# A change to a kernel

A Trainium2 kernel in raw Bass. Each change is traced through the code before it is run; then its result is given, and at the end why.

## The inputs

From the reference program:

~~~python
kernel_name = 'mk_xattn_seq_d2_seqx_r4_96f1b7'
~~~

The reference program's inputs, by name, type and shape:

~~~text
x: float32 [8, 256, 256]
ctx_1024: float32 [8, 256, 256]
L0_xattn_mmha_wq: float32 [256, 256]
L0_xattn_mmha_wq_b: float32 [256]
L0_xattn_mmha_wk: float32 [256, 256]
L0_xattn_mmha_wk_b: float32 [256]
L0_xattn_mmha_wv: float32 [256, 256]
L0_xattn_mmha_wv_b: float32 [256]
L0_xattn_mmha_wo: float32 [256, 256]
L0_xattn_mmha_wo_b: float32 [256]
L0_xattn_mha_wq: float32 [256, 256]
L0_xattn_mha_wq_b: float32 [256]
L0_xattn_mha_wk: float32 [256, 256]
L0_xattn_mha_wk_b: float32 [256]
L0_xattn_mha_wv: float32 [256, 256]
L0_xattn_mha_wv_b: float32 [256]
L0_xattn_mha_wo: float32 [256, 256]
L0_xattn_mha_wo_b: float32 [256]
L0_xattn_ln1_g: float32 [256]
L0_xattn_ln1_b: float32 [256]
L0_xattn_ln2_g: float32 [256]
L0_xattn_ln2_b: float32 [256]
L0_xattn_ln3_g: float32 [256]
L0_xattn_ln3_b: float32 [256]
L0_xattn_ffn_w1: float32 [256, 1024]
L0_xattn_ffn_b1: float32 [1024]
L0_xattn_ffn_w2: float32 [1024, 256]
L0_xattn_ffn_b2: float32 [256]
L1_xattn_sa_wq: float32 [256, 256]
L1_xattn_sa_bq: float32 [256]
L1_xattn_sa_wk: float32 [256, 256]
L1_xattn_sa_bk: float32 [256]
L1_xattn_sa_wv: float32 [256, 256]
L1_xattn_sa_bv: float32 [256]
L1_xattn_sa_wo: float32 [256, 256]
L1_xattn_sa_bo: float32 [256]
L1_xattn_ca_wq: float32 [256, 256]
L1_xattn_ca_bq: float32 [256]
L1_xattn_ca_wk: float32 [256, 256]
L1_xattn_ca_bk: float32 [256]
L1_xattn_ca_wv: float32 [256, 256]
L1_xattn_ca_bv: float32 [256]
L1_xattn_ca_wo: float32 [256, 256]
L1_xattn_ca_bo: float32 [256]
L1_xattn_ln1_g: float32 [256]
L1_xattn_ln1_b: float32 [256]
L1_xattn_ln2_g: float32 [256]
L1_xattn_ln2_b: float32 [256]
L1_xattn_ln3_g: float32 [256]
L1_xattn_ln3_b: float32 [256]
L1_xattn_router_w: float32 [256, 8]
L1_xattn_router_b: float32 [8]
L1_xattn_e_w1: float32 [8, 256, 1024]
L1_xattn_e_b1: float32 [8, 1024]
L1_xattn_e_w2: float32 [8, 1024, 256]
L1_xattn_e_b2: float32 [8, 256]
~~~

## The kernel

This version passes the check below. Parts that the changes do not touch are left out, as marked.

~~~python
from contextlib import ExitStack
import numpy as np
import concourse.bass as bass
from concourse import mybir
F32 = mybir.dt.float32
F32R = mybir.dt.float32r
BF16 = mybir.dt.bfloat16
U32 = mybir.dt.uint32
I32 = mybir.dt.int32
ALU = mybir.AluOpType
ACT = mybir.ActivationFunctionType
AX_X = mybir.AxisListType.X
P = 128
B, S, D = 8, 256, 256
H, DK = 16, 16
FF, E = 1024, 8
TILES = S // P
KC = D // P
FC = FF // P
HPC = H // KC
CALLS = 4
NCALL = CALLS * B
ALL_TILES = B * TILES
EPS = 1e-5
SCALE = DK ** -0.5
MASKED = -1e30
GROUP = 256
GT = GROUP // P
# ... lines 29 to 31 left out
SLOT_TILES = (TOP * B * S + E * (GROUP - 1)) // GROUP
assert SLOT_TILES % 2 == 1
PAIRS = SLOT_TILES // 2
# ... lines 35 to 49 left out
PRE, POST = (0, 1, FFN), (3, FINAL)
# ... lines 51 to 154 left out
def build(nc, t, out):
    with ExitStack() as ctx:
        def sb(name, shape, dt=F32):
            return ctx.enter_context(nc.sbuf_tensor(name, shape, dt))
        x_rows = nc.dram_tensor("x_rows", [P * ALL_TILES + 2 * GROUP, D], F32).ap()
        slots_x = nc.dram_tensor("slots_x", [X_TILES * GROUP, ROW], F32).ap()
        ident = sb("ident", [P, P])
        minus_half = sb("minus_half", [P, TILES])
# ... lines 163 to 171 left out
def attention_part(nc, t, x_rows, slots_x, ident, minus_half, eps, w1, w2, w1_next, w2_next, b1_expert, tile_expert, tile_source):
    with ExitStack() as ctx:
        def sb(name, shape, dt=F32):
            return ctx.enter_context(nc.sbuf_tensor(name, shape, dt))
# ... lines 176 to 179 left out
        def sem(name):
            return ctx.enter_context(nc.semaphore(name))
# ... lines 182 to 185 left out
        columns = sb("columns", [P, 3 * CALLS * KC + FC + 2 * len(PRE) * KC])
# ... lines 187 to 200 left out
        shift = {k: of_row(3 + len(POST) + i) for i, k in enumerate(POST)}
# ... lines 202 to 213 left out
        (hT_ffn, f_lo), (hidden, hidden_lo) = both_kinds(ctx, nc, "hT_ffn_final", [P, KC, S]), both_kinds(ctx, nc, "hidden", [P, FC, S])
        hT_of = dict.fromkeys((FFN, FINAL), hT_ffn)
        f_hi, hidden_hi = sb("f_hi", [P, KC, S], F32R), sb("hidden_hi", [P, FC, S], F32R)
# ... lines 217 to 223 left out
        before = sb("before", [P, P], BF16)
        ones = sb("ones", [P, P], BF16)
        logits = sb("logits", [P, TILES, E])
        index = sb("index", [P, TILES, E], U32)
# ... lines 228 to 246 left out
        both = sb("both", [P, TILES * E], BF16)
# ... lines 248 to 258 left out
        stats, mean_var, var_eps, rstd, offset = ({k: sb(f"{name}_{k}", [P, TILES] + more) for k in uses} for name, more in (("stats", [6]), ("mean_var", [2]), ("var_eps", []), ("rstd", []), ("offset", [])))
# ... lines 260 to 280 left out
        var_ready = sem("var_ready")
        rstd_ready = sem("rstd_ready")
        h_ready = sem("h_ready")
        scaled = sem("scaled")
        gained = sem("gained")
# ... lines 286 to 322 left out
        gate = sem("scatter_gate")
# ... lines 324 to 336 left out
        def bank(kind, lane, arg, j=0):
# ... lines 338 to 463 left out
        def _(pool):
# ... lines 465 to 471 left out
            def inverse_root(lane, stage):
                k = use(stage)
                pool.wait_ge(var_ready, nth("ln", lane, stage))
                other = norm_before(lane, stage)
# ... lines 476 to 512 left out
            def add_bias(lane, stage):
                if lane == 0 and stage == 0:
                    pool.wait_ge(loaded_row, 16)
                if lane == 0 and stage in loaded_bo:
                    pool.wait_ge(loaded_bo[stage], 16)
                pool.wait_ge(work_full, filled("T", lane, stage))
                pool.tensor_tensor(x[lane], x[lane], bo[stage].unsqueeze(1).to_broadcast([P, TILES, D]), ALU.add).then_inc(x_biased, 1)
            def split_rest(kind, rest, part, rest_ready, ready):
                def step(lane, c):
                    pool.wait_ge(rest_ready, nth(kind, lane, c))
                    pool.sem_inc(gate, 1)
                    pool.tensor_copy(part[1][:], rest[:]).then_inc(ready[1], 1)
                    pool.drain()
                    pool.tensor_tensor(part[2][:], rest[:], part[1][:], ALU.subtract).then_inc(ready[2], 1)
# ... lines 527 to 548 left out
        def _(pe):
# ... lines 550 to 574 left out
            def pair_products(dst, lhs, rhs, first, end):
                for m, (a, b) in enumerate(((0, 0), (1, 0), (0, 1))):
                    last = pe.matmul(dst, lhs[a], rhs[b], start=first and m == 0, stop=end and m == 2)
                return last
# ... lines 579 to 693 left out
            def turn(lane, c):
                n = CALL[c, lane]
                if n == NCALL - 1:
                    idle_at_end(lane, WARM_TURN)
                pe.wait_ge(u_ready, 2 * n + 2)
                for qt in range(TILES):
                    dst = take("turn", lane, c, qt)
                    for g in range(H // 4):
                        last = pe.transpose(dst[:, g * P:(g + 1) * P], u[:, g, qt * P:(qt + 1) * P], ident[:])
                    last.then_inc(work_full, 1)
# ... lines 704 to 747 left out
            def up(lane, j):
                if j == 0:
                    if lane == 0:
                        pe.wait_ge(w_low, FC)
                    pe.wait_ge(hT_ready, halved(lane, FFN))
                dst = take("up", lane, j)
                for m in range(2):
                    f = 2 * j + m
                    for k in range(KC):
                        last = pair_products(dst[:, m * S:(m + 1) * S], [w[:, k, f * P:(f + 1) * P] for w in (w1_hi, w1_lo)], [r[:, k, :] for r in (f_hi, f_lo)], k == 0, k == KC - 1)
                last.then_inc(work_full, 1)
            def down(lane, i):
                pe.wait_ge(hidden_ready, nth("up", lane, FC // 2 - 1))
                dst = take("down", lane, i)
                for f in range(FC):
                    last = pair_products(dst[:, 0:D], [part[:, f, i * P:(i + 1) * P] for part in (hidden_hi, hidden_lo)], [w[:, f, :] for w in (w2_hi, w2_lo)], f == 0, f == FC - 1)
                last.then_inc(work_full, 1)
# ... lines 765 to 769 left out
        def _(act):
# ... lines 771 to 802 left out
            def scale(lane, stage):
# ... lines 804 to 813 left out
            def first_part(kind, dst, bias, ready, stacked):
                def step(lane, c):
                    n = CALL[c, lane]
                    if n > 0:
                        act.wait_ge(stacked[(n - 1) % 3], STACKED * ((n - 1) // 3 + 1))
                    act.wait_ge(work_full, filled(kind, lane, c))
                    for half in range(KC):
                        last = act.activation(dst[:, half, :], bank(kind, lane, c)[:, half * S:(half + 1) * S], ACT.Identity, bias=bias[c][:, half:half + 1])
                    last.then_inc(ready, 1)
                    if kind == "q" and n < ACT_STACKS:
                        stack_q(n)
# ... lines 825 to 831 left out
            def ones_rows(i):
                act.activation(k_stack[i][PRODUCT_ROWS:SCORE_ROWS].rearrange("p h s -> p (h s)"), ident[PRODUCT_ROWS:SCORE_ROWS, 0:1].to_broadcast([SHIFT_PARTS, H * S]), ACT.Identity, bias=1.0).then_inc(ones_made, 1)
            def shift_T(lane, c):
                act.wait_ge(work_full, filled("shift", lane, c))
                act.activation(neg_max_T[0][:], bank("shift", lane, c)[0:H, 0:S], ACT.Copy).then_inc(shift_T_ready[0], 1)
            def values(lane, c):
# ... lines 838 to 842 left out
                act.sem_inc(v_ready, 1)
# ... lines 844 to 850 left out
            def out_T(lane, c):
# ... lines 852 to 856 left out
                act.sem_inc(freed("out_T", lane, c), 1)
            def up(lane, j):
                if j == 0 and lane > 0:
                    act.wait_ge(work_full, filled("down", lane - 1, TILES - 1))
                act.wait_ge(work_full, filled("up", lane, j))
                for m in range(2):
                    f = 2 * j + m
                    act.activation(hidden[:, f, :], bank("up", lane, j)[:, m * S:(m + 1) * S], ACT.Relu, bias=b1[:, f:f + 1])
                act.drain()
                act.sem_inc(freed("up", lane, j), 1)
                act.activation(hidden_hi[:, 2 * j:2 * j + 2, :], hidden[:, 2 * j:2 * j + 2, :], ACT.Copy).then_inc(hidden_high, 1)
# ... lines 868 to 872 left out
            def exps(lane, arg):
# ... lines 874 to 879 left out
                act.activation(probs_of(n, hd)[:, 0:width], s2[hd % 2][:, 0:width], ACT.Exp, scale=SCALE).then_inc(probs_ready, 1)
            def share(lane, i):
# ... lines 882 to 890 left out
        def _(dve):
            def norm(lane, stage):
# ... lines 893 to 897 left out
                other = norm_before(lane, stage)
                if other:
                    dve.wait_ge(rstd_ready, nth("ln", *other))
# ... lines 901 to 906 left out
                dve.sem_inc(var_ready, 1)
# ... lines 908 to 911 left out
            def apply_norm(lane, stage):
# ... lines 913 to 919 left out
                dve.wait_ge(rstd_ready, nth("ln", lane, stage))
# ... lines 921 to 927 left out
            def rest(kind, first, dst, bias, first_ready, ready):
                def step(lane, c):
                    if lane == 0 and c == 0 and kind == "q":
                        dve.wait_ge(loaded_columns, 16)
                    dve.wait_ge(first_ready, nth(kind, lane, c))
                    for half in range(KC):
                        dve.scalar_tensor_tensor(out=dst[:, half, :], in0=bank(kind, lane, c)[:, half * S:(half + 1) * S], scalar=bias[c][:, half:half + 1],
                                                 in1=first[:, half, :], op0=ALU.add, op1=ALU.subtract)
                    dve.drain()
                    dve.sem_inc(ready, 1)
                    dve.sem_inc(freed(kind, lane, c), 1)
                return step
            def row_max(lane, arg):
# ... lines 941 to 944 left out
                if CAUSAL[c]:
                    dve.tensor_tensor_reduce(src[:, 0:S], src[:, 0:S], mask_qk[:].rearrange("p b s -> p (b s)"), -1.0, -MASKED, ALU.add, ALU.min, neg_max[:, 1, hd:hd + 1])
                    dve.tensor_tensor_reduce(src[:, S:S + P], src[:, S:S + P], mask_qk[:, 1, :], -1.0, -MASKED, ALU.add, ALU.min, neg_max[:, 0, hd:hd + 1]).then_inc(s1_free, 1)
                else:
                    dve.tensor_reduce(neg_max[:, :, hd], src[:].rearrange("p (t s) -> p t s", t=TILES), AX_X, ALU.max, negate=True).then_inc(s1_free, 1)
                if hd == H - 1:
                    dve.drain()
                    dve.sem_inc(maxima_ready, 1)
            def rest_of_shift(lane, c):
                dve.wait_ge(shift_T_ready[0], nth("shift", lane, c))
                dve.tensor_tensor(neg_max_T[1][:], bank("shift", lane, c)[0:H, 0:S], neg_max_T[0][:], ALU.subtract).then_inc(shift_T_ready[1], 1)
                dve.drain()
                dve.sem_inc(freed("shift", lane, c), 1)
            def normalise(lane, c):
                take_o(filled("out_T", lane, c))
                for qt in range(TILES):
                    dve.wait_ge(work_full, filled("turn", lane, c, qt))
# ... lines 962 to 964 left out
                    dve.tensor_tensor(o[:, qt, :].rearrange("p (h d) -> p h d", d=DK), src[:, :, 0:DK],
                                      inv_sum[:, qt, :].unsqueeze(2).to_broadcast([P, H, DK]), ALU.mult).then_inc(freed("turn", lane, c, qt), 1)
                dve.drain()
                dve.sem_inc(o_ready, 1)
            def attended(lane, c):
                dve.wait_ge(work_full, filled("wo", lane, c))
                dve.wait_ge(x_biased, nth("bias", lane, c))
                dve.tensor_tensor(x[lane], x[lane], bank("wo", lane, c)[:].rearrange("p (t d) -> p t d", t=TILES), ALU.add).then_inc(freed("wo", lane, c), 1)
                dve.drain()
            def fed_forward(lane, i):
                dve.wait_ge(work_full, filled("down", lane, i))
                dve.wait_ge(x_biased, nth("bias", lane, FFN))
                dve.tensor_tensor(x[lane][:, i, :], x[lane][:, i, :], bank("down", lane, i)[:, 0:D], ALU.add).then_inc(x_ready, 1)
                dve.drain()
                dve.sem_inc(freed("down", lane, i), 1)
# ... lines 980 to 983 left out
            def rest_of_rows(lane, stage):
# ... lines 985 to 990 left out
                else:
# ... lines 992 to 994 left out
                    dve.sem_inc(freed("T", lane, stage), 1)
# ... lines 996 to 1003 left out
            def rest_of_hidden(lane, j):
                dve.wait_ge(hidden_high, nth("up", lane, j))
                f = slice(2 * j, 2 * j + 2)
                dve.tensor_tensor(hidden_lo[:, f, :], hidden[:, f, :], hidden_hi[:, f, :].bitcast(F32), ALU.subtract).then_inc(hidden_ready, 1)
            def choose(lane, stage):
                dve.wait_ge(work_full, filled("router", lane, stage))
                src = bank("router", lane, stage)[:, 0:TILES * E].rearrange("p (t e) -> p t e", e=E)
                dve.tensor_tensor(logits[:], src, router_b.unsqueeze(1).to_broadcast([P, TILES, E]), ALU.add).then_inc(freed("router", lane, stage), 1)
# ... lines 1012 to 1015 left out
            def pick(lane, stage):
# ... lines 1017 to 1024 left out
                dve.tensor_tensor(both[:].rearrange("p (t e) -> p t e", e=E), chosen[:, 0], chosen[:, 1], ALU.add).then_inc(both_ready, 1)
                dve.tensor_tensor(gap[:], ordered, top[:, :, 0:1].to_broadcast([P, TILES, E]), ALU.subtract).then_inc(gaps_ready, 1)
                dve.tensor_copy(x_row[lane][:, :, EXPERT], index[:, :, 0])
            def share(lane, i):
                if i == 1:
# ... lines 1030 to 1034 left out
                    dve.scalar_tensor_tensor(out=ratio[:], in0=gap[:, :, 1], scalar=-1.0, in1=total[:], op0=ALU.add, op1=ALU.mult).then_inc(gaps_ready, 1)
# ... lines 1036 to 1066 left out
            def give_slots(lane, stage):
# ... lines 1068 to 1073 left out
                dve.sem_inc(freed("rank", lane, stage), 1)
# ... lines 1075 to 1090 left out
            run({"ln": others(norm), "apply": others(apply_norm), "q": rest("q", q_part[0], q_rest, bq, q_part_ready[0], q_rest_ready), "k": rest("k", k_part[0], k_rest, bk, k_part_ready[0], k_rest_ready),
                 "max": row_max, "shift": rest_of_shift, "turn": normalise, "wo": attended, "T": rest_of_rows, "split": split, "ctx": split_context, "up": rest_of_hidden, "halve": halve, "down": fed_forward, "router": choose, "pick": pick, "rank": give_slots, "place": place, "share": share}, LAG["vector"])
            tiles_of_experts()
def moe_part(nc, t, out, x_rows, slots_x, ident, minus_half, eps, w1_first, w2_first, w1_next, w2_next, b1, tile_expert, tile_source):
    with ExitStack() as ctx:
        def sb(name, shape, dt=F32):
            return ctx.enter_context(nc.sbuf_tensor(name, shape, dt))
        def two(name, shape, dt=F32):
            return [sb(f"{name}{i}", shape, dt) for i in range(2)]
        def sem(name):
# ... lines 1101 to 1106 stand in the diff
        w2_hi, w2_lo = two("e_w2_hi", [P, FC, D], F32R), two("e_w2_lo", [P, FC, D], F32R)
        b1_e = two("e_b1_", [P, FC + 1])
        b2_e = two("e_b2_", [P, D])
        rows = two("rows", [P, GT, D])
        about = two("about", [P, GT, ROW - D])
        rows_hi, rows_lo = two("rows_hi", [P, KC, GROUP], F32R), two("rows_lo", [P, KC, GROUP], F32R)
        hidden = sb("e_hidden", [P, FC, GROUP])
        hidden_hi, hidden_lo = two("e_hidden_hi", [P, FC, GROUP], F32R), two("e_hidden_lo", [P, FC, GROUP], F32R)
        result = two("result", [P, GT, D])
        token, token_next = two("token", [P, GT], U32), two("token_next", [P, GT], U32)
        chosen = two("e_chosen", [P, GT])
        share = two("share", [P, GT])
        z = [sb(f"z{b}", [P, TILES, D]) for b in range(B)]
        stats = [sb(f"e_stats{b}", [P, TILES, 6]) for b in range(B)]
        mean_var = sb("e_mean_var", [P, ALL_TILES, 2])
        var_eps, rstd, offset = (sb(name, [P, ALL_TILES]) for name in ("e_var_eps", "e_rstd", "e_offset"))
        bank = [ctx.enter_context(nc.psum_tensor(f"moe{i}", [P, 512], F32)) for i in range(8)]
        up_bank, down_bank, turn_bank = bank[0:4], bank[4:6], bank[6:8]
        x_tiles = slots_x.rearrange("(s g p) d -> p (s g) d", p=P, g=GT)
        x_by_element = x_rows[0:P * ALL_TILES, :].rearrange("(p m) d -> p m d", p=P)
        gate = sem("gate")
        norm_loaded = sem("norm_loaded")
        w1_loaded = [sem(f"w1_loaded{i}") for i in range(2)]
        w2_loaded = [sem(f"w2_loaded{i}") for i in range(2)]
        b2_loaded = [sem(f"b2_loaded{i}") for i in range(2)]
        rows_loaded = [sem(f"rows_loaded{i}") for i in range(2)]
        about_loaded = [sem(f"about_loaded{i}") for i in range(2)]
# ... lines 1134 to 1144 left out
        b1_loaded = [sem(f"b1_loaded{i}") for i in range(2)]
        down_full = sem("down_full")
        row_data_ready = sem("row_data_ready")
        row_data_taken = sem("row_data_taken")
        result_ready = sem("result_ready")
        added = [sem(f"added{i}") for i in range(2)]
# ... lines 1151 to 1162 stand in the diff
            def expert(s):
                return sp.value_load(tile_expert[0:1, bass.ds(s, 1)], min_val=0, max_val=E - 1)
            def source(s):
                return sp.value_load(tile_source[0:1, bass.ds(s, 1)], min_val=0, max_val=E * EXPERT_TILES)
            def fetch_first(e, i):
                sp.dma_start(w1[i][:], t["expert_w1"][:, bass.ds(e * KC, KC), :]).then_inc(w1_loaded[i], 16)
            def fetch_second(e, i):
                sp.dma_start(w2[i][:], t["expert_w2"][:, bass.ds(e * FC, FC), :]).then_inc(w2_loaded[i], 16)
            def fetch_bias(e, i):
                sp.dma_start(b2_e[i][:].unsqueeze(1), t["expert_b2"][bass.ds(e, 1), :].partition_broadcast(P)).then_inc(b2_loaded[i], 16)
            def fetch_rows(at, i):
                sp.dma_start(rows[i][:], x_tiles[:, bass.ds(at * GT, GT), 0:D]).then_inc(rows_loaded[i], 16)
            def fetch_about(at, i):
                sp.dma_start(about[i][:], x_tiles[:, bass.ds(at * GT, GT), D:ROW]).then_inc(about_loaded[i], 16)
            def fetch_first_bias(e, i):
                sp.dma_start(b1_e[i][:].unsqueeze(1), b1[:, bass.ds(e, 1), :]).then_inc(b1_loaded[i], 16)
            fetch_rows(0, 0)
            sp.sem_inc(w1_loaded[1], 16)
# ... lines 1181 to 1183 left out
            sp.sem_inc(w2_loaded[1], 16)
            sp.wait_ge(w1_lo_ready, QUARTERS)
# ... lines 1186 to 1188 left out
            sp.wait_ge(w2_lo_ready, QUARTERS)
# ... lines 1190 to 1194 left out
            sp.wait_ge(row_data_ready, 1)
            fetch_about(2 * EXPERT_TILES, 0)
            sp.wait_ge(hidden_ready, QUARTERS)
            fetch_first_bias(2, 0)
            def step(n, i, e, at):
                sp.wait_ge(rows_T_full, n + 1)
                fetch_rows(at, i)
                sp.wait_ge(w1_lo_ready, (n + 1) * QUARTERS)
                fetch_first(e, i)
                sp.wait_ge(w2_lo_ready, (n + 1) * QUARTERS)
                fetch_second(e, i)
                sp.wait_ge(row_data_ready, n + 1)
# ... lines 1207 to 1226 stand in the diff
                sp.wait_ge(added[i], ADDED * (PAIRS + 2 - i))
# ... lines 1228 to 1237 stand in the diff
            def add_rows(n, i, nth):
                pool.wait_ge(row_data_ready, n + 1)
                pool.wait_ge(result_ready, n + 1)
                pool.sem_inc(gate, 1)
                pool.tensor_tensor(result[i][:], result[i][:], share[i][:].unsqueeze(2).to_broadcast([P, GT, D]), ALU.mult)
                pool.drain()
                pool.wait_ge(added[1 - i], ADDED * nth)
                pool.sem_inc(gate, 1)
                pool.tensor_copy(token[i][:], token_next[i][:]).then_inc(row_data_taken, 1)
                pool.drain()
                for m in range(GT):
                    pool.indirect_dma_start(x_rows, bass.IndirectOffsetOnAxis(ap=token[i][:, m:m + 1], axis=0), result[i][:, m, :], None, compute_op=ALU.add).then_inc(added[i], 16)
            for i in range(2):
                pool.memset(result[i][:], 0.0)
                pool.iota(token[i][:], pattern=[[1, GT]], base=P * ALL_TILES + i * GROUP, channel_multiplier=GT)
            pool.drain()
            pool.sem_inc(row_data_taken, 1)
# ... lines 1255 to 1283 stand in the diff
                pe.wait_ge(rows_loaded[i], 16 * nth)
                for k in range(KC):
                    for m in range(GT):
                        last = pe.transpose(turn_bank[i][:, k * GROUP + m * P:k * GROUP + (m + 1) * P], rows[i][:, m, k * P:(k + 1) * P], ident[:])
                last.then_inc(rows_T_full, 1)
            def pair_products(dst, lhs, rhs, first, end):
# ... lines 1290 to 1301 stand in the diff
                        for k in range(KC):
# ... lines 1303 to 1316 stand in the diff
                    pe.transpose(down_bank[1][:, 0:P], ident[:], ident[:])
# ... lines 1318 to 1333 stand in the diff
                if q == 0 and nth is not None:
                    act.wait_ge(w1_loaded[i], 16 * nth)
                cols = slice(q * 2 * P, (q + 1) * 2 * P)
                act.activation(w1_hi[i][:, :, cols], w1[i][:, :, cols], ACT.Copy).then_inc(w1_hi_ready, 1)
            def second_high(i, nth):
                if nth is not None:
                    act.wait_ge(w2_loaded[i], 16 * nth)
                for q in range(QUARTERS):
                    act.activation(w2_hi[i][:, 2 * q:2 * q + 2, :], w2[i][:, 2 * q:2 * q + 2, :], ACT.Copy).then_inc(w2_hi_ready, 1)
# ... lines 1343 to 1354 stand in the diff
                        f = 2 * q + m
                        last = act.activation(hidden[:, f, :], up_bank[q][:, m * GROUP:(m + 1) * GROUP], ACT.Gelu, bias=b1_e[i][:, f:f + 1])
                    last.then_inc(hidden_ready, 1)
                    act.drain()
                    act.activation(hidden_hi[i][:, 2 * q:2 * q + 2, :], hidden[:, 2 * q:2 * q + 2, :], ACT.Copy).then_inc(hidden_hi_ready, 1)
            for q in range(QUARTERS):
# ... lines 1361 to 1381 stand in the diff
                dve.wait_ge(w1_hi_ready, s * QUARTERS + q + 1)
                cols = slice(q * 2 * P, (q + 1) * 2 * P)
                dve.tensor_tensor(w1_lo[i][:, :, cols], w1[i][:, :, cols], w1_hi[i][:, :, cols].bitcast(F32), ALU.subtract).then_inc(w1_lo_ready, 1)
            def second_low(s, i, q):
                dve.wait_ge(w2_hi_ready, s * QUARTERS + q + 1)
                dve.tensor_tensor(w2_lo[i][:, 2 * q:2 * q + 2, :], w2[i][:, 2 * q:2 * q + 2, :], w2_hi[i][:, 2 * q:2 * q + 2, :].bitcast(F32), ALU.subtract).then_inc(w2_lo_ready, 1)
            def rows_low(n, i):
                dve.wait_ge(rows_hi_ready, n + 1)
                dve.tensor_tensor(rows_lo[i][:].rearrange("p k g -> p (k g)"), turn_bank[i][:], rows_hi[i][:].bitcast(F32).rearrange("p k g -> p (k g)"), ALU.subtract).then_inc(rows_lo_ready, 1)
            def hidden_low(n, i, q):
                dve.wait_ge(hidden_hi_ready, n * QUARTERS + q + 1)
                dve.tensor_tensor(hidden_lo[i][:, 2 * q:2 * q + 2, :], hidden[:, 2 * q:2 * q + 2, :], hidden_hi[i][:, 2 * q:2 * q + 2, :].bitcast(F32), ALU.subtract).then_inc(hidden_lo_ready, 1)
            def row_data(i, nth, loads):
                dve.wait_ge(about_loaded[i], 16 * loads)
                dve.wait_ge(b1_loaded[i], 16 * loads)
                if nth is not None:
                    dve.wait_ge(row_data_taken, nth)
                dve.tensor_copy(token_next[i][:], about[i][:, :, 0].bitcast(U32))
                dve.tensor_scalar(chosen[i][:], about[i][:, :, 1], b1_e[i][:, FC:FC + 1], 1.0, ALU.is_equal, ALU.subtract)
                dve.drain()
                dve.tensor_tensor(chosen[i][:], chosen[i][:], about[i][:, :, 2], ALU.add)
                dve.drain()
                dve.scalar_tensor_tensor(out=share[i][:], in0=chosen[i][:], scalar=-1.0, in1=chosen[i][:], op0=ALU.mult, op1=ALU.max).then_inc(row_data_ready, 1)
            def add_bias(n, i, nth):
                dve.wait_ge(b2_loaded[i], 16 * nth)
# ... lines 1407 to 1412 stand in the diff
            for q in range(QUARTERS):
                second_low(0, 0, q)
            for q in range(QUARTERS):
                first_low(1, 1, q)
                hidden_low(0, 0, q)
# ... lines 1418 to 1424 stand in the diff
                        first_low(n + 1, 1 - i, q)
                        hidden_low(n, i, q)
                    rows_low(n + 1, 1 - i)
                    for q in range(QUARTERS):
# ... lines 1429 to 1435 stand in the diff
                    dve.bn_stats(stats[b][:, m, :], z[b][:, m, :])
# ... lines 1437 to 1471 stand in the diff
PRE_NORMS = ["L0_xattn_ln1", "L0_xattn_ln2", "L0_xattn_ln3"]
POST_NORMS = ["L1_xattn_ln1", "L1_xattn_ln2"]
def packed(a):
    def by_rows(w):
        return w.reshape(-1, P, w.shape[-1]).transpose(1, 0, 2)
    def by_heads(w):
        return by_rows(w).reshape(P, KC, HPC, KC, DK).transpose(0, 1, 3, 4, 2).reshape(P, KC, D)
    def column(v):
        return v.reshape(-1, P).T
# ... lines 1481 to 1489 left out
    out["columns"] = np.concatenate([column_by_heads(a[b.format("q")]) for _, b in ATTENTION] + [column_by_heads(a[b.format("k")]) for _, b in ATTENTION]
                                    + [column(a[b.format("v")]) for _, b in ATTENTION] + [column(a["L0_xattn_ffn_b1"])]
                                    + [column(a[n + "_g"]) for n in PRE_NORMS] + [column(a[n + "_b"]) for n in PRE_NORMS], axis=1)
    out["row"] = np.concatenate([a[b.format("o")] for _, b in ATTENTION[0:2]] + [a["L0_xattn_ffn_b2"]] + [a[n + "_g"] for n in POST_NORMS] + [a[n + "_b"] for n in POST_NORMS]
                                + [a["L1_xattn_router_b"]] + [a[b.format("o")] for _, b in ATTENTION[2:4]])
    out["expert_w1"] = a["L1_xattn_e_w1"].reshape(E * KC, P, FF).transpose(1, 0, 2)
    out["expert_w2"] = a["L1_xattn_e_w2"].reshape(E * FC, P, D).transpose(1, 0, 2)
# ... lines 1497 to 1502 stand in the diff
    from concourse.bass_utils import run_bass_kernel_spmd
    nc = bacc.Bacc("TRN2", target_bir_lowering=False, num_devices=1)
    arrays, tensors = {}, {}
    for name, value in packed({name: np.asarray(value) for name, value in inputs.items()}).items():
        a = np.ascontiguousarray(value)
# ... lines 1508 to 1513 left out
~~~

## The check

Each version is built for the chip and then run in the instruction-level simulator with its race detector on. The run must end, and the outputs must be finite and agree with the reference within bounds. A version can fail by a data race, a semaphore race, a deadlock, NaN or inf, wrong values, a read of memory that it has not written, or a refusal by the build. The simulator fills memory that was never written with NaN and refuses most reads of bytes that still belong to an earlier tile.

## Change 1, to the kernel above

~~~diff
--- before.py
+++ after.py
@@ -1101,6 +1101,8 @@
             return ctx.enter_context(nc.semaphore(name))
         gain = sb("ln3_gain", [P, D])
         shift = sb("ln3_shift", [P, D])
+        columns = sb("ln3_columns", [P, 2 * KC])
+        turned = two("turned", [P, KC, TILES * P])
         w1 = [w1_first[0], w1_next[0]]
         w2 = [w2_first[0], w2_next[0]]
         w1_hi, w1_lo = two("e_w1_hi", [P, KC, FF], F32R), two("e_w1_lo", [P, KC, FF], F32R)
@@ -1151,12 +1153,17 @@
         z_loaded = [sem(f"z_loaded{b}") for b in range(B)]
         var_ready, rstd_ready, offset_ready = sem("e_var_ready"), sem("e_rstd_ready"), sem("e_offset_ready")
         normal_ready, gained = sem("normal_ready"), sem("e_gained")
+        z_turned, z_scaled, z_back = sem("z_turned"), sem("z_scaled"), sem("z_back")
         y_ready = sem("y_ready")
         y_out = sem("y_out")
         QUARTERS = FC // 2
         ADDED = 16 * GT
         last_tile = SLOT_TILES - 1
-        GAIN_BY_DVE = (3, 6)
+        LOOPED = PAIRS - 1
+        TURNED = (2, 4)
+        GAIN_BY_POOL = (0, 1, 3, 5, 6)
+        ENDED = (0, 1, 3, 2, 5, 4, 6, 7)
+        GROUPS = ((0,), (1,), (2, 3), (4, 5), (6, 7))
         block = ctx.enter_context(nc.Block())
         @block.sync
         def _(sp):
@@ -1207,20 +1214,24 @@
                 fetch_about(at, i)
                 sp.wait_ge(hidden_ready, (n + 1) * QUARTERS)
                 fetch_first_bias(e, i)
-            with sp.Fori(0, PAIRS) as j:
+            with sp.Fori(0, LOOPED) as j:
                 for i in (1, 0):
                     n = j * 2 + 2 - i
                     e, next_e, at = expert(n + 2), expert(n + 1), source(n + 2)
                     step(n, i, e, at)
                     sp.wait_ge(result_ready, n)
                     fetch_bias(next_e, 1 - i)
+            last_e = expert(last_tile)
+            sp.wait_ge(result_ready, last_tile - 1)
+            fetch_bias(last_e, 0)
+            sp.dma_start(columns[:], t["end_columns"]).then_inc(norm_loaded, 16)
             for i in range(2):
-                sp.wait_ge(w1_loaded[i], 16 * (PAIRS + 1))
-                sp.wait_ge(w2_loaded[i], 16 * (PAIRS + 1))
-                sp.wait_ge(b2_loaded[i], 16 * (PAIRS + 1))
-                sp.wait_ge(rows_loaded[i], 16 * (PAIRS + 2 - i))
-                sp.wait_ge(about_loaded[i], 16 * (PAIRS + 2 - i))
-                sp.wait_ge(b1_loaded[i], 16 * (PAIRS + 2 - i))
+                sp.wait_ge(w1_loaded[i], 16 * PAIRS)
+                sp.wait_ge(w2_loaded[i], 16 * PAIRS)
+                sp.wait_ge(b2_loaded[i], 16 * (PAIRS + 1 - i))
+                sp.wait_ge(rows_loaded[i], 16 * (PAIRS + 1 - i))
+                sp.wait_ge(about_loaded[i], 16 * (PAIRS + 1 - i))
+                sp.wait_ge(b1_loaded[i], 16 * (PAIRS + 1 - i))
             sp.dma_start(gain[:], t["end_gain"].partition_broadcast(P)).then_inc(norm_loaded, 16)
             sp.dma_start(shift[:], t["end_shift"].partition_broadcast(P)).then_inc(norm_loaded, 16)
             for i in range(2):
@@ -1228,10 +1239,10 @@
             for b in range(B):
                 sp.dma_start(z[b][:], x_by_element[:, b * TILES:(b + 1) * TILES, :]).then_inc(z_loaded[b], 16)
             out_rows = out.rearrange("b (t p) d -> p (b t) d", p=P)
-            for b in range(B):
-                sp.wait_ge(y_ready, b + 1)
+            for b in ENDED:
+                sp.wait_ge(y_ready, ENDED.index(b) + 1)
                 sp.dma_start(out_rows[:, b * TILES:(b + 1) * TILES, :], z[b][:]).then_inc(y_out, 16)
-            sp.wait_ge(norm_loaded, 16 * 2)
+            sp.wait_ge(norm_loaded, 16 * 3)
             sp.wait_ge(y_out, 16 * B)
         @block.gpsimd
         def _(pool):
@@ -1255,29 +1266,41 @@
             for i in range(2):
                 for m in range(GT):
                     pool.indirect_dma_start(x_rows, bass.IndirectOffsetOnAxis(ap=token[i][:, m:m + 1], axis=0), result[i][:, m, :], None).then_inc(added[i], 16)
-            with pool.Fori(0, PAIRS) as j:
+            with pool.Fori(0, LOOPED) as j:
                 for i in (1, 0):
                     n = j * 2 + 2 - i
                     add_rows(n - 1, 1 - i, j + 2 - i)
-            add_rows(last_tile, 0, PAIRS + 1)
-            def inverse_root(pair):
-                both = slice(pair * 2 * TILES, (pair + 1) * 2 * TILES)
-                pool.wait_ge(var_ready, pair + 1)
-                pool.tensor_tensor(rstd[:, both], var_eps[:, both], minus_half[:, 0:1].to_broadcast([P, 2 * TILES]), ALU.pow).then_inc(rstd_ready, 1)
+            add_rows(last_tile - 2, 0, PAIRS)
+            add_rows(last_tile - 1, 1, PAIRS + 1)
+            pool.wait_ge(row_data_ready, last_tile + 1)
+            pool.wait_ge(added[1], ADDED * (PAIRS + 1))
+            pool.sem_inc(gate, 1)
+            pool.tensor_copy(token[0][:], token_next[0][:]).then_inc(row_data_taken, 1)
+            pool.drain()
+            for m in range(GT):
+                pool.wait_ge(result_ready, last_tile + 1 + m)
+                pool.sem_inc(gate, 1)
+                pool.tensor_tensor(result[0][:, m, :], result[0][:, m, :], share[0][:, m:m + 1].to_broadcast([P, D]), ALU.mult)
+                pool.drain()
+                pool.indirect_dma_start(x_rows, bass.IndirectOffsetOnAxis(ap=token[0][:, m:m + 1], axis=0), result[0][:, m, :], None, compute_op=ALU.add).then_inc(added[0], 16)
+            def inverse_root(g):
+                some = slice(GROUPS[g][0] * TILES, (GROUPS[g][-1] + 1) * TILES)
+                pool.wait_ge(var_ready, g + 1)
+                pool.tensor_tensor(rstd[:, some], var_eps[:, some], minus_half[:, 0:1].to_broadcast([P, len(GROUPS[g]) * TILES]), ALU.pow).then_inc(rstd_ready, 1)
             def gain_of(b):
                 pool.wait_ge(normal_ready, b + 1)
                 pool.tensor_tensor(z[b][:], z[b][:], gain[:].unsqueeze(1).to_broadcast([P, TILES, D]), ALU.mult).then_inc(gained, 1)
-            pool.wait_ge(norm_loaded, 16 * 2)
+            pool.wait_ge(norm_loaded, 16 * 3)
             inverse_root(0)
             inverse_root(1)
             gain_of(0)
             inverse_root(2)
             gain_of(1)
             inverse_root(3)
-            gain_of(2)
-            for b in range(3, B):
-                if b not in GAIN_BY_DVE:
-                    gain_of(b)
+            gain_of(3)
+            inverse_root(4)
+            gain_of(5)
+            gain_of(6)
         @block.tensor
         def _(pe):
             def turn(n, i, nth):
@@ -1290,12 +1313,12 @@
                 for m, (a, b) in enumerate(((0, 0), (1, 0), (0, 1))):
                     last = pe.matmul(dst, lhs[a], rhs[b], start=first and m == 0, stop=end and m == 2)
                 return last
-            def up(n, i, quarters=range(QUARTERS)):
+            def up(n, i, quarters=range(QUARTERS), first=False):
                 if quarters[0] == 0:
                     pe.wait_ge(rows_lo_ready, n + 1)
                 for q in quarters:
                     pe.wait_ge(w1_lo_ready, n * QUARTERS + q + 1)
-                    if not isinstance(n, int):
+                    if not first:
                         pe.wait_ge(hidden_ready, (n - 1) * QUARTERS + q + 1)
                     for m in range(2):
                         f = 2 * q + m
@@ -1303,14 +1326,16 @@
                             last = pair_products(up_bank[q][:, m * GROUP:(m + 1) * GROUP], [w[i][:, k, f * P:(f + 1) * P] for w in (w1_hi, w1_lo)],
                                                  [r[i][:, k, :] for r in (rows_hi, rows_lo)], k == 0, k == KC - 1)
                     last.then_inc(up_full, 1)
-            def down(n, i):
+            def down(n, i, apart=False):
                 for m in range(GT):
                     for f in range(FC):
                         if m == 0 and f % 2 == 0:
                             pe.wait_ge(w2_lo_ready, n * QUARTERS + f // 2 + 1)
                             pe.wait_ge(hidden_lo_ready, n * QUARTERS + f // 2 + 1)
-                        last = pair_products(down_bank[i][:, m * D:(m + 1) * D], [h[i][:, f, m * P:(m + 1) * P] for h in (hidden_hi, hidden_lo)],
+                        last = pair_products((turn_bank[1] if apart and m else down_bank[i])[:, m * D:(m + 1) * D], [h[i][:, f, m * P:(m + 1) * P] for h in (hidden_hi, hidden_lo)],
                                              [w[i][:, f, :] for w in (w2_hi, w2_lo)], f == 0, f == FC - 1)
+                    if apart and m < GT - 1:
+                        last.then_inc(down_full, 1)
                 last.then_inc(down_full, 1)
             def idle(turns):
                 for _ in range(turns):
@@ -1318,16 +1343,37 @@
             idle(WARM_ROWS)
             turn(0, 0, 1)
             idle(WARM_HALVES)
-            up(0, 0, range(0, 2))
+            up(0, 0, range(0, 2), first=True)
             turn(1, 1, 1)
-            up(0, 0, range(2, QUARTERS))
-            with pe.Fori(0, PAIRS) as j:
+            up(0, 0, range(2, QUARTERS), first=True)
+            with pe.Fori(0, LOOPED) as j:
                 for i in (1, 0):
                     n = j * 2 + 2 - i
                     up(n, i)
                     turn(n + 1, 1 - i, j + 2)
                     down(n - 1, 1 - i)
-            down(last_tile, 0)
+            up(last_tile - 1, 1)
+            turn(last_tile, 0, PAIRS + 1)
+            down(last_tile - 2, 0)
+            down(last_tile - 1, 1)
+            up(last_tile, 0)
+            down(last_tile, 0, apart=True)
+            def turn_rows(u):
+                b = TURNED[u]
+                pe.wait_ge(normal_ready, b + 1)
+                for k in range(KC):
+                    for m in range(TILES):
+                        last = pe.transpose(up_bank[u][:, k * TILES * P + m * P:k * TILES * P + (m + 1) * P], z[b][:, m, k * P:(k + 1) * P], ident[:])
+                last.then_inc(z_turned, 1)
+            def turn_back(u):
+                pe.wait_ge(z_scaled, u + 1)
+                for m in range(TILES):
+                    for k in range(KC):
+                        last = pe.transpose(turn_bank[u][:, m * D + k * P:m * D + (k + 1) * P], turned[u][:, k, m * P:(m + 1) * P], ident[:])
+                last.then_inc(z_back, 1)
+            for u in range(len(TURNED)):
+                turn_rows(u)
+                turn_back(u)
         @block.scalar
         def _(act):
             def first_high(i, nth, q):
@@ -1343,12 +1389,13 @@
             def rows_high(n, i):
                 act.wait_ge(rows_T_full, n + 1)
                 act.activation(rows_hi[i][:].rearrange("p k g -> p (k g)"), turn_bank[i][:], ACT.Copy).then_inc(rows_hi_ready, 1)
-            def step(n, i, nth, quarters=range(QUARTERS)):
+            def step(n, i, nth, quarters=range(QUARTERS), first=False):
                 if quarters[0] == 0:
                     act.wait_ge(b1_loaded[i], 16 * nth)
                 for q in quarters:
-                    first_high(1 - i, nth, q)
-                    if not isinstance(n, int):
+                    if n is not last_tile:
+                        first_high(1 - i, nth, q)
+                    if not first:
                         act.wait_ge(hidden_lo_ready, (n - 1) * QUARTERS + q + 1)
                     act.wait_ge(up_full, n * QUARTERS + q + 1)
                     for m in range(2):
@@ -1361,21 +1408,41 @@
                 first_high(0, None, q)
             rows_high(0, 0)
             second_high(0, None)
-            step(0, 0, 1, range(0, 2))
+            step(0, 0, 1, range(0, 2), first=True)
             rows_high(1, 1)
-            step(0, 0, 1, range(2, QUARTERS))
-            with act.Fori(0, PAIRS) as j:
+            step(0, 0, 1, range(2, QUARTERS), first=True)
+            with act.Fori(0, LOOPED) as j:
                 for i in (1, 0):
                     n = j * 2 + 2 - i
                     step(n, i, j + 2 - i)
                     rows_high(n + 1, 1 - i)
                     second_high(i, j + 1)
-            for b in range(B):
-                act.wait_ge(offset_ready, b // 2 + 1)
+            step(last_tile - 1, 1, PAIRS)
+            rows_high(last_tile, 0)
+            second_high(1, PAIRS)
+            act.wait_ge(down_full, last_tile - 1)
+            second_high(0, PAIRS)
+            step(last_tile, 0, PAIRS + 1)
+            def normal(b):
+                act.wait_ge(offset_ready, [b in group for group in GROUPS].index(True) + 1)
                 for m in range(TILES):
                     at = b * TILES + m
                     last = act.activation(z[b][:, m, :], z[b][:, m, :], ACT.Identity, scale=rstd[:, at:at + 1], bias=offset[:, at:at + 1])
                 last.then_inc(normal_ready, 1)
+            def scale_turned(u):
+                act.wait_ge(z_turned, u + 1)
+                for k in range(KC):
+                    last = act.activation(turned[u][:, k, :], up_bank[u][:, k * TILES * P:(k + 1) * TILES * P], ACT.Identity, scale=columns[:, k:k + 1], bias=columns[:, KC + k:KC + k + 1])
+                last.then_inc(z_scaled, 1)
+            act.wait_ge(norm_loaded, 16 * 3)
+            for b in range(4):
+                normal(b)
+            scale_turned(0)
+            for b in range(4, 6):
+                normal(b)
+            scale_turned(1)
+            for b in range(6, B):
+                normal(b)
         @block.vector
         def _(dve):
             def first_low(s, i, q):
@@ -1407,6 +1474,12 @@
                 dve.wait_ge(added[i], ADDED * nth)
                 dve.wait_ge(down_full, n + 1)
                 dve.tensor_tensor(result[i][:], down_bank[i][:].rearrange("p (g d) -> p g d", g=GT), b2_e[i][:].unsqueeze(1).to_broadcast([P, GT, D]), ALU.add).then_inc(result_ready, 1)
+            def add_bias_apart():
+                dve.wait_ge(b2_loaded[0], 16 * (PAIRS + 1))
+                dve.wait_ge(added[0], ADDED * (PAIRS + 1))
+                for m in range(GT):
+                    dve.wait_ge(down_full, last_tile + 1 + m)
+                    dve.tensor_tensor(result[0][:, m, :], (turn_bank[1] if m else down_bank[0])[:, m * D:(m + 1) * D], b2_e[0][:], ALU.add).then_inc(result_ready, 1)
             for q in range(QUARTERS):
                 first_low(0, 0, q)
             rows_low(0, 0)
@@ -1418,7 +1491,7 @@
                 if q == 1:
                     rows_low(1, 1)
             row_data(0, None, 1)
-            with dve.Fori(0, PAIRS) as j:
+            with dve.Fori(0, LOOPED) as j:
                 for i in (1, 0):
                     n = j * 2 + 2 - i
                     for q in range(QUARTERS):
@@ -1429,7 +1502,21 @@
                         second_low(n, i, q)
                     row_data(i, n, j + 2 - i)
                     add_bias(n - 1, 1 - i, j + 1)
-            add_bias(last_tile, 0, PAIRS + 1)
+            for q in range(QUARTERS):
+                first_low(last_tile, 0, q)
+                hidden_low(last_tile - 1, 1, q)
+            rows_low(last_tile, 0)
+            for q in range(QUARTERS):
+                second_low(last_tile - 1, 1, q)
+            row_data(1, last_tile - 1, PAIRS)
+            add_bias(last_tile - 2, 0, PAIRS)
+            for q in range(QUARTERS):
+                second_low(last_tile, 0, q)
+            row_data(0, last_tile, PAIRS + 1)
+            add_bias(last_tile - 1, 1, PAIRS)
+            for q in range(QUARTERS):
+                hidden_low(last_tile, 0, q)
+            add_bias_apart()
             def moments(b):
                 dve.wait_ge(z_loaded[b], 16)
                 for m in range(TILES):
@@ -1437,35 +1524,41 @@
                 dve.drain()
                 for m in range(TILES):
                     dve.bn_aggr(mean_var[:, b * TILES + m, :], stats[b][:, m, :])
-            def variances(pair):
-                both = slice(pair * 2 * TILES, (pair + 1) * 2 * TILES)
-                moments(2 * pair)
-                moments(2 * pair + 1)
-                dve.drain()
-                dve.tensor_scalar(var_eps[:, both], mean_var[:, both, 1], EPS, None, ALU.add).then_inc(var_ready, 1)
-            def offset_of(pair):
-                both = slice(pair * 2 * TILES, (pair + 1) * 2 * TILES)
-                dve.wait_ge(rstd_ready, pair + 1)
-                dve.scalar_tensor_tensor(out=offset[:, both], in0=mean_var[:, both, 0], scalar=-1.0, in1=rstd[:, both], op0=ALU.mult, op1=ALU.mult).then_inc(offset_ready, 1)
+            def variances(g):
+                some = slice(GROUPS[g][0] * TILES, (GROUPS[g][-1] + 1) * TILES)
+                for b in GROUPS[g]:
+                    moments(b)
+                dve.drain()
+                dve.tensor_scalar(var_eps[:, some], mean_var[:, some, 1], EPS, None, ALU.add).then_inc(var_ready, 1)
+            def offset_of(g):
+                some = slice(GROUPS[g][0] * TILES, (GROUPS[g][-1] + 1) * TILES)
+                dve.wait_ge(rstd_ready, g + 1)
+                dve.scalar_tensor_tensor(out=offset[:, some], in0=mean_var[:, some, 0], scalar=-1.0, in1=rstd[:, some], op0=ALU.mult, op1=ALU.mult).then_inc(offset_ready, 1)
             def gain_of(b):
                 dve.wait_ge(normal_ready, b + 1)
                 dve.tensor_tensor(z[b][:], z[b][:], gain[:].unsqueeze(1).to_broadcast([P, TILES, D]), ALU.mult)
                 dve.drain()
             def shift_of(b):
-                if b in GAIN_BY_DVE:
+                if b in GAIN_BY_POOL:
+                    dve.wait_ge(gained, GAIN_BY_POOL.index(b) + 1)
+                else:
                     gain_of(b)
+                dve.tensor_tensor(z[b][:], z[b][:], shift[:].unsqueeze(1).to_broadcast([P, TILES, D]), ALU.add).then_inc(y_ready, 1)
+            def take_back(u):
+                dve.wait_ge(z_back, u + 1)
+                dve.tensor_copy(z[TURNED[u]][:].rearrange("p t d -> p (t d)"), turn_bank[u][:]).then_inc(y_ready, 1)
+            dve.wait_ge(norm_loaded, 16 * 3)
+            for g in range(len(GROUPS)):
+                variances(g)
+                if g > 0:
+                    offset_of(g - 1)
+            shift_of(0)
+            offset_of(len(GROUPS) - 1)
+            for b in ENDED[1:]:
+                if b in TURNED:
+                    take_back(TURNED.index(b))
                 else:
-                    dve.wait_ge(gained, b + 1 - sum(other < b for other in GAIN_BY_DVE))
-                dve.tensor_tensor(z[b][:], z[b][:], shift[:].unsqueeze(1).to_broadcast([P, TILES, D]), ALU.add).then_inc(y_ready, 1)
-            dve.wait_ge(norm_loaded, 16 * 2)
-            for pair in range(B // 2):
-                variances(pair)
-                if pair > 0:
-                    offset_of(pair - 1)
-            shift_of(0)
-            offset_of(B // 2 - 1)
-            for b in range(1, B):
-                shift_of(b)
+                    shift_of(b)
 _OUT = ((B, S, D), "float32")
 ATTENTION = [("L0_xattn_mmha_w{}", "L0_xattn_mmha_w{}_b"), ("L0_xattn_mha_w{}", "L0_xattn_mha_w{}_b"),
              ("L1_xattn_sa_w{}", "L1_xattn_sa_b{}"), ("L1_xattn_ca_w{}", "L1_xattn_ca_b{}")]
@@ -1497,6 +1590,7 @@
     out["expert_b1"] = a["L1_xattn_e_b1"].reshape(E, FC, P).transpose(2, 0, 1)
     out["expert_b2"] = a["L1_xattn_e_b2"]
     out["end_gain"], out["end_shift"] = a["L1_xattn_ln3_g"], a["L1_xattn_ln3_b"]
+    out["end_columns"] = np.concatenate([column(a["L1_xattn_ln3_g"]), column(a["L1_xattn_ln3_b"])], axis=1)
     return out
 def kernel(**inputs):
     from concourse import bacc
~~~

### Trace

1. Hunks in order.
 - Allocations: `columns` [P,4] (16 B) and `turned` 2×[P,2,256] fp32 (2 KiB each).
 - Semaphores `z_turned`, `z_scaled`, `z_back`. Constants `LOOPED`, `TURNED`, `GAIN_BY_POOL`, `ENDED`, `GROUPS`.
 - SP: loop shortened, b2 of the last tile fetched after it, `columns` DMA, final counts, output order.
 - Pool: loop shortened, tiles 20 to 22 peeled, last scatter split by m, groups for `rstd`.
 - PE: `first` flag, `apart` (second half in `turn_bank[1]`), peeled tail, `turn_rows`/`turn_back` in `up_bank[0..1]` and `turn_bank[0..1]`.
 - ACT: peeled tail, `normal`, `scale_turned`.
 - DVE: `add_bias_apart`, peeled tail, groups, `take_back`.
 - Host: `end_columns`.

2. Constants. With TOP taken as 2, SLOT_TILES = (4096+2040)//256 = 23, which agrees with the odd assertion. So PAIRS = 11, LOOPED = 10, last_tile = 22. The four up banks imply QUARTERS = 4 and FC = 8. Loops now cover n = 1..20; n = 21 and 22 are peeled, and the former dummy tile 23 is gone.

3. Do the SP load counts still match? In the loop, step n fetches tile n+2 into buffer i; n = 20 fetches tile 22.
 - `w1_loaded[1]`: 16 from `sp.sem_inc`, then n = 1,3..19, ten loads: 11×16. `w1_loaded[0]`: one early load plus ten: 11×16. Both meet `16 * PAIRS`; w2 is the same.
 - `rows_loaded[0]`: tiles 0,2..22 give 12; `[1]`: tiles 1..21 give 11. That is `PAIRS + 1 - i`; about and b1 are alike.
 - `b2_loaded[1]`: tiles 1..21, 11. `b2_loaded[0]`: tiles 0..20, 11, plus the extra `fetch_bias(last_e, 0)`, 12. The old final wait of 12 on each shows that the left-out prologue issues one each.
 The extra fetch overwrites `b2_e[0]` only after `result_ready` reaches 21, when tile 20 has been read.

4. Pool scatters. `added[i]` begins at one ADDED of 32. Loop trips handle tiles 0..19: tile 0 waits `added[1]` ≥ 1 unit, tile 1 waits `added[0]` ≥ 2, tile 11 (j=5) waits 7. Peeled tile 20 gets PAIRS = 11 units of `added[1]` (initial plus tiles 1..19), tile 21 gets 12 of `added[0]`, and tile 22 gets 12 of `added[1]`. The totals, 13 and 12, meet SP's `ADDED * (PAIRS + 2 - i)`.
 Can the early `token[0]` copy hit a running scatter? Tile 20's finish was already awaited by `add_rows(last_tile - 1, 1, PAIRS + 1)`. The page on DMA says that only the full completion count means landed data, and these are full counts.

5. Last result by halves. PE's `down(..., apart=True)` raises `down_full` to 23 after m=0 and 24 after m=1; DVE waits `last_tile + 1 + m` = 23, 24. `result_ready` becomes 23, 24, which Pool waits for. Each half touches its own columns of `result[0]`. DVE first waits `added[0]` ≥ 12 units, tile 20's scatter, and b2 count 12. `share[0]` is covered by `row_data_ready` ≥ 23. The Pool multiply is drained before its DMA.

6. Is `turn_bank[1]` free for that half? Its last readers are `rows_high(21)` and `rows_low(21)`; `up(21)` waited `rows_lo_ready` ≥ 22, and rows_low waits for rows_high. DVE reads `down_bank[0]` while PE fills `turn_bank[1]`: separate banks, hence no collision. Each half's first matmul starts its own group.

7. `down_bank` reuse. There is no explicit wait. `down(21)` waits for hidden_lo of 21, which DVE produces after `add_bias(19)`. `down(22)` waits for hidden_low(22), placed after `add_bias(20)` and `add_bias(21)`. Both banks are free at those points.

8. ACT tail. `step(21)` runs `first_high(0, 11, q)`; w1 tile 22 is load 11. `w1_hi[0]` was last read by up(20), whose `up_full` ACT had seen. `second_high(1, 11)` follows up(21), which PE issues after down(19). The moved `second_high(0, 11)` overwrites `w2_hi[0]`, which down(20) reads; without up(22) in front this would race. The line `act.wait_ge(down_full, last_tile - 1)` asks for 21, so down(20) has finished, and it had itself waited for second_low(20). `step(22)` skips `first_high` because the identical object `last_tile` is passed; in loops n is an expression and in the prologue 0.

9. Deadlock over the tail? ACT's wait needs down(20), whose inputs are from DVE trip 20. DVE then passes first_low(22), hidden_low(21), rows_low(22) and second_low(21). `row_data(1, 21)` needs `row_data_taken` ≥ 21: one initial plus tiles 0..19, available after add_bias(19). `row_data(0, 22)` needs 22, satisfied after add_bias(20), which precedes it. down(21) precedes up(22), and DVE places hidden_low(22) after add_bias(21). The chain has no cycle.

10. Normalisation groups. DVE: variances 0, 1, offset 0, variances 2, offset 1, variances 3, offset 2, variances 4, offset 3, shift 0, offset 4. Pool: roots 0, 1, gain 0, root 2, gain 1, root 3, gain 3, root 4, gains 5, 6. Offset 2 needs root 3 of five, behind gain 0, which needs normal(0), from offset 0: available. Offset 4 needs root 4, behind gain 3, needing normal(3), from offset 2 (`offset_ready` 3). ACT's `scale_turned(0)` before normal(4) needs only PE, which needs `normal_ready` ≥ 3. `scale_turned(1)` needs turn_rows(1) at `normal_ready` ≥ 5, after turn_back(0). No loop of waits results.

11. `gained` is 1..5 for batches 0,1,3,5,6, matching `GAIN_BY_POOL.index(b) + 1`. Batch 7 goes through DVE's `gain_of`, waiting `normal_ready` 8. DVE finishes 0,1,3,2,5,4,6,7, exactly SP's `ENDED` order, so no wrong batch is stored.

12. Layout of the transposed batches. `turn_rows` puts feature k*128+p on partition p, tokens at k*256+m*128. `column(v)` is `v.reshape(-1, P).T`, so `columns[:, k]` is gain and `columns[:, KC + k]` shift of that feature. `turn_back` writes m*D+k*P, which `take_back` copies as (t d). Fp32 throughout; matrices are 128×128. ACT waits `norm_loaded` 48 before reading `columns`.

13. Bank reuse there. `up_bank[u]`: last read by the Gelu activations of step 22, drained before `normal`; PE waits `normal_ready`. `turn_bank[1]`: DVE's add_bias_apart precedes result_ready, scatters, z loads, drained moments and finally z_scaled. `take_back` overwrites z only after z_back, past all PE reads of it. Each u has its own `turned`, read after `z_scaled`.

14. Space grows about 4 KiB. Printed expert buffers plus the passed weights come to roughly 175 KiB against about 208; the builder's unseen outer tensors leave the total incomplete.

15. No fault found. The riskiest new access is ACT's `second_high(0, PAIRS)` over `w2_hi[0]`, closed by `act.wait_ge(down_full, last_tile - 1)`. The forecast is a pass, with residual doubt over unseen lines.

Verdict before the run: it passes the check (chance of passing: 88 in 100).

### Result

The version passed the check. It also gave the right result on a Trainium2 chip.

## Why change 1 passed

A near version failed with a data race:

~~~text
PsumBankConflict: PSUM bank conflict (core 0): DVE READ(moe4) and the earlier PE WRITE(moe4) both use PSUM bank 4, partitions 0-31, and nothing orders them: the earlier instruction is PE instruction #7938 and engine DVE is only synchronized with PE instructions through #7919.
Prior Instruction I-17206 :  PE Matmult out=[dt.float32@moe4_set+256:[[512, 128], [1, 256]]] in=[dt.float32r@e_w2_hi0_set+1536:[[2048, 128], [1, 256]], dt.float32r@e_hidden_hi0_set+1664:[[2048, 128], [1, 128]]] start_tensor_calc=False stop_tensor_calc=False tile_size=(128, 128) tile_position=(0, 0) 
[cut]
~~~

From that version to this one:

~~~diff
--- before.py
+++ after.py
@@ -1333,5 +1333,5 @@
                             pe.wait_ge(w2_lo_ready, n * QUARTERS + f // 2 + 1)
                             pe.wait_ge(hidden_lo_ready, n * QUARTERS + f // 2 + 1)
-                        last = pair_products(down_bank[i][:, m * D:(m + 1) * D], [h[i][:, f, m * P:(m + 1) * P] for h in (hidden_hi, hidden_lo)],
+                        last = pair_products((turn_bank[1] if apart and m else down_bank[i])[:, m * D:(m + 1) * D], [h[i][:, f, m * P:(m + 1) * P] for h in (hidden_hi, hidden_lo)],
                                              [w[i][:, f, :] for w in (w2_hi, w2_lo)], f == 0, f == FC - 1)
                     if apart and m < GT - 1:
@@ -1480,5 +1480,5 @@
                 for m in range(GT):
                     dve.wait_ge(down_full, last_tile + 1 + m)
-                    dve.tensor_tensor(result[0][:, m, :], down_bank[0][:, m * D:(m + 1) * D], b2_e[0][:], ALU.add).then_inc(result_ready, 1)
+                    dve.tensor_tensor(result[0][:, m, :], (turn_bank[1] if m else down_bank[0])[:, m * D:(m + 1) * D], b2_e[0][:], ALU.add).then_inc(result_ready, 1)
             for q in range(QUARTERS):
                 first_low(0, 0, q)
~~~

The easiest place to break was the last tile's `down`. With `apart`, PE raises `down_full` after half 0 (`m < GT - 1`) and goes on with half 1. DVE waits only for `last_tile + 1 + m`, so it reads half 0 while half 1 is being multiplied. The line that keeps this right is `(turn_bank[1] if apart and m else down_bank[i])`, matched by `(turn_bank[1] if m else down_bank[0])` in `add_bias_apart`: the read and the running matmuls use different PSUM banks.

The near version left both halves in `down_bank[0]`, which is `moe4`. Its message shows exactly this pair. The matmul operands `e_w2_hi0_set+1536` and `e_hidden_hi0_set+1664` give f = 6, m = 1 (6·256 and 6·256+128), the first product of that f. DVE is synchronized through #7919, and six f's of three matmuls plus one make 19, so #7938. Columns 256 to 511 are disjoint from those read, but the conflict goes by bank. The message names the bank and partitions; the Trainium skill's PSUM page has the rule: bank × quadrant, not address, and disjoint columns still collide.

`turn_bank[1]` is free by then: its last readers are `rows_high` and `rows_low` of tile 21, before `rows_lo_ready` lets PE run `up(last_tile - 1, 1)`. The near version on a chip: not run.

The trace in hindsight. The forecast was right. Step 6 decided it: it traced the last readers of `turn_bank[1]` and stated that DVE reads `down_bank[0]` while PE fills another bank, which is what the near version lacks. The recounts agree: scatter totals of 13 and 12 units, `row_data_taken` of 21 and 22, and `down_full` of 23 and 24. Step 2 took TOP as 2, which is on a left-out line, and step 3 inferred the early loads from counts because most prologue fetches are left out. The pass settles step 14's space doubt for the build, and the chip gave the right result in the run made. Steps 9 and 10, on deadlock, are borne out.

To carry over. When a matmul result is released in parts, so that another engine reads one part while TensorE writes the next, check that the parts lie in different PSUM banks (or quadrants), since disjoint columns do not help, and that the borrowed bank's last readers are ordered before the write.
